# A change to a kernel

A Trainium2 kernel in Tile for eight cores. Each change is traced through the code before it is run; then its result is given, and at the end why.

## The inputs

From the reference program:

~~~python
kernel_name = 'mk_prb_d1_jaxref_r4_0bb327'
_drawn_inputs = setup_float32
def setup_float32(seed: int=0):
    np.random.seed(seed)
    _w = jnp.asarray
    def _L0_attn_setup():
        import jax, jax.numpy as jnp
        import numpy as np
        H = 16
        SEG = 512
        DIL = 8
        BLOCK_M = 64
        key = jax.random.key(0)
        k1, k2, k3 = jax.random.split(key, 3)
        B, M, D = (2, 2048, 256)
        x = jax.random.normal(k1, (B, M, D), dtype=jnp.float32)
        Wqkv = jax.random.normal(k2, (3 * D, D), dtype=jnp.float32) * 0.02
        Wout = jax.random.normal(k3, (D, D), dtype=jnp.float32) * 0.02
        return {'x': x, 'Wqkv': Wqkv, 'Wout': Wout}
    _L0_attn_in = _L0_attn_setup()
    def _L0_ffn_setup():
        import jax, jax.numpy as jnp
        import numpy as np
        HIDDEN = 256
        INTER = 1024
        key = jax.random.key(0)
        k1, k2, k3, k4, k5 = jax.random.split(key, 5)
        hidden_states = jax.random.normal(k1, (4, 512, HIDDEN), dtype=jnp.float32)
        W1 = jax.random.normal(k2, (HIDDEN, INTER), dtype=jnp.float32) * (1.0 / np.sqrt(HIDDEN))
        b1 = jax.random.normal(k3, (INTER,), dtype=jnp.float32) * 0.02
        W2 = jax.random.normal(k4, (INTER, HIDDEN), dtype=jnp.float32) * (1.0 / np.sqrt(INTER))
        b2 = jax.random.normal(k5, (HIDDEN,), dtype=jnp.float32) * 0.02
        return {'hidden_states': hidden_states, 'W1': W1, 'b1': b1, 'W2': W2, 'b2': b2}
    _L0_ffn_in = _L0_ffn_setup()
    _d = {'L0_attn_x': _L0_attn_in['x'], 'L0_attn_Wqkv': _L0_attn_in['Wqkv'], 'L0_attn_Wout': _L0_attn_in['Wout'], 'L0_ffn_W1': _L0_ffn_in['W1'], 'L0_ffn_b1': _L0_ffn_in['b1'], 'L0_ffn_W2': _L0_ffn_in['W2'], 'L0_ffn_b2': _L0_ffn_in['b2']}
    _x0 = _d['L0_attn_x']
    _d['L0_attn_x'] = jax.random.normal(jax.random.fold_in(jax.random.key(0), 1), (16, 1024, 256), dtype=_x0.dtype)
    del _x0
    return _d
def setup_float32(seed=0):
    import zlib
    import numpy as np
    out = dict(_drawn_inputs(seed))
    spreads = {}
    factors = {'L0_attn_Wqkv': 5.357, 'L0_attn_Wout': 5.332, 'L0_ffn_b1': 4.93, 'L0_ffn_b2': 3.541}
    for name, (base, spread) in spreads.items():
        noise = np.random.default_rng([zlib.crc32(name.encode()), seed]).standard_normal(out[name].shape)
        drawn = base * np.exp(spread * noise) if base else spread * noise
        out[name] = jnp.asarray(drawn.astype(out[name].dtype))
    for name, factor in factors.items():
        out[name] = (out[name] * factor).astype(out[name].dtype)
    return out
def setup_inputs():
    return {k: jnp.asarray(v).astype(jnp.bfloat16) for k, v in setup_float32(0).items()}
~~~

## The kernel

This version passes the check below.

~~~python
import numpy as np
import ml_dtypes
import concourse.bass as bass
import concourse.tile as tile
from concourse import mybir
from concourse.libnrt import ArmIdentity, get_dma_mask_from_physical
BF = mybir.dt.bfloat16
F32 = mybir.dt.float32
ACT = mybir.ActivationFunctionType
ALU = mybir.AluOpType
AX = mybir.AxisListType
NSEG = 4
NJ = 4
D = 256
INTER = 1024
PA = {ArmIdentity(k, n=128).logical: ArmIdentity(k, n=128).pa for k in range(128)}
ORDER = """
vbd:G warm:A bn_0_0:D bn_0_2:D rs_0_0:A wqt_0:P0 wqt_1:P1 xn_0_1:D rs_0_2:A xn_0_0:D wqe_1:A
xt_0_0:P2 xn_0_3:D xn_0_2:D wqe_0:A wqt_2:P3 bn_1_0:D xt_0_1:P1 xte_0_0:A b1t:P0 xte_0_1:A b1e:D
bn_1_2:D f1a_0_0:P2 wqe_2:A kk_0:P0 f1_0_6:P1 kke_0:A rs_1_0:G qq_0_1:P3 bn_2_0:D f1e_0_6:A
f1_0_0:P f1_0_2:P0 qqe_0_1:A f1_0_4:P1 f1e_0_0:A xn_1_3:G sc_0_1_0:P0 xn_1_1:D sc_0_1_1:P1
f1e_0_4:A f1_0_5:P3 xn_1_2:D xn_1_0:D f1e_0_2:A mx_0_1_0:D f1a_0_1:P2 rs_2_0:G xt_1:P1 f1e_0_5:A
qq_0_0:P0 xte_1:A mx_0_1_1:D rd_2_2:G f1_0_3:P3 f1_0_1:P xn_2_3:G qqe_0_0:A f1_1_1:P1 sb_0_1_0:D
f1e_0_1:A f1_1_5:P0 f1e_0_3:A xn_2_2:G f1_1_0:P2 sb_0_1_1:D f1e_1_1:A kk_1:P3 sc_0_0_1:P0
kke_1:A xn_2_1:G f1e_1_5:A f1_1_6:P1 bn_3_0:D f1e_1_0:A f1_1_2:P3 f1_1_4:P0 f1e_1_6:A xn_2_0:G
f1e_1_2:A sc_0_0_0:P1 f1e_1_4:D vv_0:P2 ex_0_1_0:A kb_1:G mx_0_0_1:D xt_2:P1 rd_2_1:G qq_1_0:P3
vve_0:A rs_3_0:G xte_2:A f1_1_7:P0 mx_0_0_0:D qq_1_1:P2 qqe_1_0:A f1_2_3:P1 sb_0_0_1:D xn_3_1:G
qqe_1_1:A qq_2_1:P3 f1e_2_3:A qq_2_0:P2 sb_0_0_0:D f1e_1_7:A xk_2:G sc_1_1_1:P0 qqe_2_0:A
kk_2:P1 xn_3_2:G vv_2:P0 qqe_2_1:A mx_1_1_1:D sc_1_1_0:P1 kke_2:A vve_2:A wot:P2 xn_3_3:G
ex_0_1_1:A f1_2_0:P3 mx_1_1_0:D f1_0_7:P1 woe:A f2_0_0_0:P0 rd_1_0:G sb_1_1_1:D f1e_0_7:A
f2_0_1_0:P kb_2:G ex_0_0_1:A f1_2_6:P2 xn_3_0:G sb_1_1_0:D f1_1_3:P1 f1e_2_0:A f2_0_1_1:P
f1e_2_6:A rd_1_1:G f1e_1_3:D sc_2_1_1:P0 sc_2_1_0:P1 ex_0_0_0:A xt_3:P3 rd_2_0:G mx_2_1_1:D
rd_3_3:G ad_0_1:P2 xte_3:A f1_2_5:P1 mx_2_1_0:D xk_1:G f2_0_0_1:P ln_0_1:A rd_3_2:G ad_0_0:P3
f1e_2_5:A sb_2_1_1:D f1_2_4:P2 rd_0_0:G ln_0_0:A an_0_0:P1 rd_2_3:G f1e_2_4:A sb_2_1_0:D
qq_3_1:P3 rd_1_3:G re_0_0:A f1_3_4:P2 rd_3_0:G qqe_3_1:A nm_0_0:D sc_1_0_1:P0 f1e_3_4:A xk_3:G
sc_1_0_0:P1 an_0_1:P3 mx_1_0_0:D re_0_1:A kk_3:P1 rd_0_3:G f2_0_2_0:P2 kke_3:A ex_1_1_1:A
f2_0_3_0:P rd_0_1:G mx_1_0_1:D f2_0_2_1:P kb_3:G ex_2_1_1:A f1_3_0:P1 rd_1_2:G nm_0_1:D
f2_0_3_1:P f1e_3_0:A rd_3_1:G sb_1_0_1:D op_0_1:P f1_2_2:P3 ex_1_1_0:A rd_0_2:G f1_3_1:P1
sb_1_0_0:D f1e_2_2:A op_0_0:P op_0_3:P op_0_2:P f1e_3_1:A fi_0_0:D vv_1:P3 ex_1_0_0:A
sc_2_0_0:P0 fi_0_1:D sc_2_0_1:P1 f2_1_0_0:P1 mx_2_0_0:D vve_1:A f2_1_0_1:P ex_1_0_1:A f1_2_1:P0
mx_2_0_1:D ad_1_1:P2 f1e_2_1:A ad_1_0:P3 f2_1_1_0:P ln_1_0:A sb_2_0_0:D qq_3_0:P0 re_1_0:A
f2_1_1_1:P ln_1_1:A sb_2_0_1:D an_1_0:P3 qqe_3_0:A f1_3_7:P2 re_1_1:A nm_1_0:D an_1_1:P0
f1e_3_7:A sc_3_1_1:P0 nm_1_1:D sc_3_1_0:P1 ex_2_0_0:A f2_1_2_0:P3 mx_3_1_0:D op_1_0:P f2_1_2_1:P
ex_2_1_0:A op_1_1:P mx_3_1_1:D f1_2_7:P2 ex_2_0_1:A f2_1_3_0:P fi_1_0:D f2_1_3_1:P f1e_2_7:A
sb_3_1_0:D ad_2_1:P0 ad_2_0:P1 an_2_1:P2 ln_2_0:A op_1_2:P sb_3_1_1:D op_1_3:P ln_2_1:A
f2_2_2_0:P1 re_2_1:A an_2_0:P0 fi_1_1:D sc_3_0_1:P1 re_2_0:A sc_3_0_0:P0 nm_2_1:D vv_3:P3
f2_2_2_1:P mx_3_0_0:D vve_3:A ex_3_1_0:A f1_3_2:P2 f2_2_0_0:P3 nm_2_0:D f1e_3_2:A f2_2_3_0:P
mx_3_0_1:D ex_3_1_1:A f2_2_3_1:P op_2_2:P f1_3_6:P0 sb_3_0_0:D op_2_3:P f1e_3_6:A ad_3_1:P2
fi_2_1:D f2_2_1_0:P ex_3_0_0:A op_2_1:P sb_3_0_1:D op_2_0:P f2_2_0_1:P ln_3_1:A f1_3_3:P0
ex_3_0_1:A f2_2_1_1:P f1e_3_3:D an_3_1:P1 re_3_1:A fi_2_0:D ad_3_0:P2 f1_3_5:P0 ln_3_0:A
nm_3_1:D an_3_0:P3 f1e_3_5:D re_3_0:A f2_3_2_0:P0 nm_3_0:D f2_3_2_1:P op_3_2:P f2_3_1_0:P2
fi_3_2:D f2_3_1_1:P op_3_1:P f2_3_3_0:P1 fi_3_1:D op_3_3:P f2_3_3_1:P f2_3_0_0:P1 fi_3_3:D
f2_3_0_1:P op_3_0:P fi_3_0:D
"""
PE_SUB = []
WARM = 7
F1_HALVES = [(0, 0), (0, 1)]
SPLIT = 2
STORES = """
own_0_0 own_0_1 own_0_2 own_0_3 recv_0 recv_1 recv_2 recv_3 own_1_0 own_1_1 recv_4 own_1_2
own_1_3 recv_5 recv_6 recv_7 own_2_2 own_2_3 recv_8 recv_9 own_2_0 own_2_1 recv_10 recv_11
own_3_2 own_3_1 recv_12 own_3_3 recv_13 own_3_0 recv_14 recv_15 recv_16
"""
PO_POOLS = "spsp"
def input_shard_spec():
    return {"L0_attn_x": (("core_a", "core_b", "hbm"), None, None)}
def kernel(tc, ins, outs):
    nc = tc.nc
    x, Wqkv, Wout = ins["L0_attn_x"], ins["L0_attn_Wqkv"], ins["L0_attn_Wout"]
    W1, b1, W2, b2 = ins["L0_ffn_W1"], ins["L0_ffn_b1"], ins["L0_ffn_W2"], ins["L0_ffn_b2"]
    out = outs[0]
    xv = x.rearrange("b t d -> (b t) d").rearrange("(s j p) d -> s p j d", s=NSEG, j=NJ, p=128)
    ov = out.rearrange("b t d -> (b t) d").rearrange(
        "(r s j p) d -> s j p r d", r=8, s=NSEG, j=NJ, p=128)
    ident_d = nc.inline_tensor(np.eye(128, dtype=ml_dtypes.bfloat16), name="ident_c")
    p = np.arange(128)
    mask_np = np.stack([((p // 16) % 2 == 0), ((p // 16) % 2 == 1)], axis=1).astype(np.float32)
    mask_d = nc.inline_tensor(mask_np, name="mask_c")
    with (
        tc.sbuf_pool(name="const", bufs=1) as cp,
        tc.sbuf_pool(name="persist", bufs=1) as pp,
        tc.sbuf_pool(name="work", bufs=2) as wp,
        tc.psum_pool(name="ps_sc", bufs=1) as ps_sc,
        tc.psum_pool(name="ps_p", bufs=1) as ps_p,
    ):
        xs = [pp.tile([128, NJ, D], BF, name=f"x{s}") for s in range(NSEG)]
        ident = cp.tile([128, 128], BF, name="ident")
        mask = cp.tile([128, 2], F32, name="mask")
        wqkv_raw = cp.tile([128, 6, D], BF, name="wqkv_raw")
        wout_raw = cp.tile([128, 2, D], BF, name="wout_raw")
        w1 = cp.tile([128, 2, INTER], BF, name="w1")
        w2 = cp.tile([128, 8, D], BF, name="w2")
        b1r = cp.tile([8, 128], BF, name="b1r")
        b2b = cp.tile([128, D], BF, name="b2b")
        wqkv_v = Wqkv.rearrange("(c p) d -> p c d", p=128)
        nc.sync.dma_start(out=xs[0][:, 0:2], in_=xv[0][:, 0:2])
        nc.scalar.dma_start(out=xs[0][:, 2:4], in_=xv[0][:, 2:4])
        nc.sync.dma_start(out=wqkv_raw[:, 0:2], in_=wqkv_v[:, 0:2])
        nc.scalar.dma_start(out=ident[:], in_=ident_d[:, :])
        for e in (2, 4):
            nc.sync.dma_start(out=wqkv_raw[:, e:e + 2], in_=wqkv_v[:, e:e + 2])
        nc.sync.dma_start(out=xs[1][:], in_=xv[1])
        nc.sync.dma_start(out=b1r[:], in_=b1.rearrange("(c p) -> c p", p=128))
        nc.sync.dma_start(out=mask[:], in_=mask_d[:, :])
        w1_v = W1.rearrange("(c p) i -> p c i", p=128)
        for i in (0, 512):
            nc.sync.dma_start(out=w1[:, :, i:i + 512], in_=w1_v[:, :, i:i + 512])
        nc.sync.dma_start(out=xs[2][:], in_=xv[2])
        nc.sync.dma_start(out=xs[3][:], in_=xv[3])
        nc.sync.dma_start(out=wout_raw[:], in_=Wout.rearrange("(c p) d -> p c d", p=128))
        nc.sync.dma_start(out=w2[:], in_=W2.rearrange("(c p) d -> p c d", p=128))
        nc.sync.dma_start(out=b2b[:], in_=b2[:].partition_broadcast(128))
        vbd = pp.tile([128, NSEG, 8, 32], BF, name="vbd")
        wqkvT = cp.tile([128, 2, 3 * D], BF, name="wqkvT")
        woutT = cp.tile([128, 2, D], BF, name="woutT")
        b1T = cp.tile([128, 8], F32, name="b1T")
        rx = pp.tile([128, NSEG, 7, NJ, D], BF, name="rx")
        def per_seg(pool, shape, dt, name):
            return [pool.tile(shape, dt, name=f"{name}{s}") for s in range(NSEG)]
        sts = per_seg(pp, [128, NJ, 6], F32, "st")
        mvs = per_seg(pp, [128, NJ, 2], F32, "mv")
        lnvs = per_seg(pp, [128, NJ], F32, "lnv")
        rstds = per_seg(pp, [128, NJ], F32, "rstd")
        xns = per_seg(pp, [128, NJ, D], BF, "xn")
        xnTs = per_seg(pp, [128, 2, 512], BF, "xnT")
        qTs = per_seg(pp, [128, 2, 512], BF, "qT")
        kbds = per_seg(pp, [128, 2, 2, 64], BF, "kbd")
        xbs = per_seg(pp, [128, NJ, D], F32, "xb")
        hTs = per_seg(pp, [128, 8, 512], BF, "hT")
        atTs = qTs
        ofs = xns
        live = {}
        czs = [pp.tile([128, 4, 32], BF, name=f"cz{k}") for k in range(2)] if PE_SUB else []
        wz = xns[NSEG - 1][:].rearrange("p a b -> p (a b)")[:, 0:512]
        mhalf = cp.tile([128, NJ], F32, name="mhalf")
        eps_ln = cp.tile([128, 1], F32, name="eps_ln")
        eps_den = cp.tile([128, 1], F32, name="eps_den")
        onesbd = cp.tile([128, 32], BF, name="onesbd")
        ws = per_seg(pp, [128, 8, 512], BF, "w")
        sds = [pp.tile([128, 1024], BF, name=f"sd{k}") for k in range(4 if PE_SUB else 5)]
        sds.append(wqkv_raw[:].rearrange("p a b -> p (a b)")[:, 0:1024])
        free_sd = list(range(len(sds)))
        def wtile(s):
            return ws[s]
        E = mybir.EngineType
        by_letter = {"P": nc.tensor, "A": nc.scalar, "D": nc.vector, "G": nc.gpsimd}
        banks = [ps_p.tile([128, 512], F32, name=f"p{k}") for k in range(4)]
        scs = [ps_sc.tile([128, 2, 512], F32, name=f"sc{k}") for k in range(2)]
        slot = [0]
        def bank(shape, dt):
            t = banks[slot[0]][:] if dt is F32 else banks[slot[0]][:].bitcast(dt)
            t = t[:, 0:int(np.prod(shape[1:]))]
            return t if len(shape) == 2 else t.rearrange("p (a b) -> p a b", a=shape[1])
        def copy(eng, dst, src):
            (nc.scalar.copy if eng is nc.scalar else nc.vector.tensor_copy)(dst, src)
        def xk(s, dc):
            return xnTs[s][:, dc].rearrange("p (k e) -> p k e", e=8)[:, :, 0]
        def u_warm(eng):
            nc.scalar.preload_act_table_set("natural_log_exp_and_others")
        def u_vbd(eng):
            nc.gpsimd.memset(vbd[:], 0.0)
            nc.gpsimd.memset(onesbd[:], 0.0)
            nc.gpsimd.memset(onesbd[0:64, 0:16], 1.0)
            nc.gpsimd.memset(onesbd[64:128, 16:32], 1.0)
            if PE_SUB:
                for cz in czs:
                    nc.gpsimd.memset(cz[:], 0.0)
        def u_wqt(eng, part):
            e0, e1 = ((0, 2), (2, 4), (4, 6))[part]
            pt = live["wq", part] = bank([128, 2, (e1 - e0) * 128], BF)
            for dc in range(2):
                for ec in range(e0, e1):
                    nc.tensor.transpose(pt[:, dc, (ec - e0) * 128:(ec - e0 + 1) * 128],
                                        wqkv_raw[:, ec, dc * 128:(dc + 1) * 128], ident[:])
        def u_wqe(eng, part):
            e0, e1 = ((0, 2), (2, 4), (4, 6))[part]
            copy(eng, wqkvT[:, :, e0 * 128:e1 * 128], live["wq", part][:])
        def u_b1t(eng):
            live["b1"] = bank([128, 8], BF)
            nc.tensor.transpose(live["b1"][:], b1r[:], ident[0:8, 0:8])
        def u_b1e(eng):
            copy(eng, b1T[:], live["b1"][:])
        def u_wot(eng):
            pt = live["wo"] = bank([128, 2, D], BF)
            for dc in range(2):
                for ec in range(2):
                    nc.tensor.transpose(pt[:, dc, ec * 128:(ec + 1) * 128],
                                        wout_raw[:, ec, dc * 128:(dc + 1) * 128], ident[:])
        def u_woe(eng):
            copy(eng, woutT[:], live["wo"][:])
        def u_bn(eng, s, a):
            b = a + 2 if s < 2 else NJ
            for j in range(a, b):
                nc.vector.bn_stats(sts[s][:, j, :], xs[s][:, j, :])
            for j in range(a, b):
                nc.vector.bn_aggr(mvs[s][:, j, :], sts[s][:, j, :])
        def u_rs(eng, s, a):
            b = a + 2 if s == 0 else NJ
            if eng is nc.scalar:
                nc.scalar.activation(lnvs[s][:, a:b], mvs[s][:, a:b, 1], ACT.Ln, bias=eps_ln[:])
                nc.scalar.activation(rstds[s][:, a:b], lnvs[s][:, a:b], ACT.Exp, scale=-0.5)
            else:
                nc.gpsimd.tensor_scalar(lnvs[s][:, a:b], mvs[s][:, a:b, 1], 1e-5, None, ALU.add)
                nc.gpsimd.tensor_tensor(rstds[s][:, a:b], lnvs[s][:, a:b], mhalf[:, a:b], ALU.pow)
        def u_xn(eng, s, j):
            eng.tensor_scalar(xns[s][:, j, :], xs[s][:, j, :], mvs[s][:, j, 0:1],
                              rstds[s][:, j:j + 1], ALU.subtract, ALU.mult)
        def u_rd(eng, s, j):
            nc.gpsimd.tensor_tensor(xbs[s][:, j, :], xs[s][:, j, :], b2b[:], ALU.add)
        def u_xt(eng, s, h=None):
            j0, j1 = (0, NJ) if h is None else (2 * h, 2 * h + 2)
            pt = live["xt", s, h] = bank([128, 2, (j1 - j0) * 128], BF)
            for j in range(j0, j1):
                for dc in range(2):
                    nc.tensor.transpose(pt[:, dc, (j - j0) * 128:(j - j0 + 1) * 128],
                                        xns[s][:, j, dc * 128:(dc + 1) * 128], ident[:])
        def u_xte(eng, s, h=None):
            dst = xnTs[s][:] if h is None else xnTs[s][:, :, h * 256:(h + 1) * 256]
            copy(eng, dst, live["xt", s, h][:])
        def u_kk(eng, s):
            pk = live["kk", s] = bank([128, 2, 64], F32)
            for c in range(2):
                for dc in range(2):
                    nc.tensor.matmul(pk[:, c, :], wqkvT[:, dc, D + c * 128:D + (c + 1) * 128],
                                     xk(s, dc), start=(dc == 0), stop=(dc == 1))
        def u_kke(eng, s):
            pk = live["kk", s]
            if s > 0:
                kr = live["kr", s] = wp.tile([128, 2, 64], BF, name="kr")
                copy(eng, kr[:], pk[:])
                return
            for h2 in range(2):
                if eng is nc.scalar:
                    eng.activation(kbds[s][:, :, h2, :], pk[:], ACT.Copy, scale=mask[:, h2:h2 + 1])
                else:
                    eng.tensor_scalar(kbds[s][:, :, h2, :], pk[:], mask[:, h2:h2 + 1], None, ALU.mult)
        def u_kb(eng, s):
            nc.gpsimd.tensor_tensor(kbds[s][:], live["kr", s][:].unsqueeze(2).broadcast_to([128, 2, 2, 64]),
                                    mask[:].unsqueeze(1).unsqueeze(3).broadcast_to([128, 2, 2, 64]), ALU.mult)
        def u_qq(eng, s, c):
            pq = live["qq", s, c] = bank([128, 512], F32)
            for dc in range(2):
                nc.tensor.matmul(pq[:], wqkvT[:, dc, c * 128:(c + 1) * 128], xnTs[s][:, dc, :],
                                 start=(dc == 0), stop=(dc == 1))
        def u_qqe(eng, s, c):
            copy(eng, qTs[s][:, c, :], live["qq", s, c][:])
        def u_xk(eng, s):
            live["xk", s] = wp.tile([128, 2, 128], BF, name="xk")
            for h2 in range(2):
                eng.tensor_copy(live["xk", s][:, :, 64 * h2:64 * h2 + 64],
                                xnTs[s][:].rearrange("p c (k e) -> p c k e", e=8)[:, :, :, 0])
        def u_vv(eng, s):
            pv = live["vv", s] = bank([128, 8, 32], F32)
            for dc in range(2):
                if s > 0:
                    nc.tensor.matmul(pv[:].rearrange("p a b -> p (a b)"), live["xk", s][:, dc, :],
                                     wqkvT[:, dc, 2 * D:3 * D], start=(dc == 0), stop=(dc == 1))
                    continue
                for h2 in range(2):
                    nc.tensor.matmul(pv[64 * h2:64 * h2 + 64].rearrange("p a b -> p (a b)"), xk(s, dc),
                                     wqkvT[:, dc, 2 * D:3 * D], start=(dc == 0), stop=(dc == 1))
        def u_vve(eng, s):
            pv = live["vv", s]
            copy(eng, vbd[0:64, s, :, 0:16], pv[0:64, :, 0:16])
            copy(eng, vbd[64:128, s, :, 16:32], pv[64:128, :, 16:32])
        def blocks(sc):
            return sc[:].rearrange("p h (n m) -> p (h n) m", m=64)
        def u_sc(eng, s, c, h):
            sc = live["sc", s, c, h] = scs[slot[0]]
            for k in range(2):
                rows = slice(64 * h + 32 * k, 64 * h + 32 * k + 32)
                nc.tensor.matmul(sc[:, k, :], kbds[s][rows, c].rearrange("p a b -> p (a b)"),
                                 qTs[s][rows, c, :], start=True, stop=(s, c, h) not in PE_SUB)
        def u_mx(eng, s, c, h):
            if (s, c, h) in PE_SUB:
                cm = live["mx", s, c, h] = czs[PE_SUB.index((s, c, h)) % 2]
                dst = cm[:, 2 * h:2 * h + 2, 0:8]
                src = live["sc", s, c, h][:].rearrange("p h (n m) -> p h n m", m=64)
            else:
                cm = live["mx", s, c, h] = wp.tile([128, 16], F32, name="cm", bufs=4)
                dst, src = cm[:], blocks(live["sc", s, c, h])
            nc.vector.tensor_reduce(dst, src, AX.X, ALU.max)
        def u_ct(eng, s, c, h):
            pt = live["ct", s, c, h] = bank([128, 128], BF)
            nc.tensor.transpose(pt[:], live["mx", s, c, h][:].rearrange("p a b -> p (a b)"), ident[:])
        def u_cte(eng, s, c, h):
            cT = live["cT", s, c, h] = wp.tile([128, 128], BF, name="cT", bufs=2)
            rows = slice(64 * h, 64 * h + 64)
            copy(eng, cT[rows, :], live["ct", s, c, h][rows, :])
        def u_cs(eng, s, c, h):
            for k in range(2):
                rows = slice(64 * h + 32 * k, 64 * h + 32 * k + 32)
                nc.tensor.matmul(live["sc", s, c, h][:, k, :], live["cT", s, c, h][rows, :], ind[rows, :],
                                 start=False, stop=True)
        def u_sb(eng, s, c, h):
            live["sd", s, c, h] = free_sd.pop(0)
            sd = live["sb", s, c, h] = sds[live["sd", s, c, h]]
            nc.vector.tensor_tensor(sd[:, 0:1024].rearrange("p (n m) -> p n m", m=64), blocks(live["sc", s, c, h]),
                                    live["mx", s, c, h][:].unsqueeze(2).broadcast_to([128, 16, 64]),
                                    ALU.subtract)
        def u_ex(eng, s, c, h):
            g = c * 4 + 2 * h
            src = (live["sc", s, c, h][:].rearrange("p k m -> p (k m)") if (s, c, h) in PE_SUB
                   else live["sb", s, c, h][:, 0:1024])
            nc.scalar.activation(wtile(s)[:, g:g + 2, :].rearrange("p a b -> p (a b)"), src, ACT.Exp, scale=0.25)
            if (s, c, h) not in PE_SUB:
                free_sd.append(live["sd", s, c, h])
        def u_an(eng, s, c):
            pn = live["an", s, c] = bank([128, 512], F32)
            for k in range(4):
                nc.tensor.matmul(pn[32 * k:32 * k + 32, :], vbd[:, s, 4 * c + k, :], wtile(s)[:, 4 * c + k, :],
                                 start=True, stop=True)
        def u_ad(eng, s, c):
            pd = live["ad", s, c] = bank([128, 512], F32)
            for k in range(4):
                nc.tensor.matmul(pd[32 * k:32 * k + 32, :], onesbd[:], wtile(s)[:, 4 * c + k, :],
                                 start=True, stop=True)
        def u_ln(eng, s, c):
            rec = live["re", s, c] = wp.tile([128, 512], F32, name="rec", bufs=3)
            nc.scalar.activation(rec[:], live["ad", s, c][:], ACT.Ln, bias=eps_den[:])
        def u_re(eng, s, c):
            rec = live["re", s, c]
            nc.scalar.activation(rec[:], rec[:], ACT.Exp, scale=-1.0)
        def u_nm(eng, s, c):
            nc.vector.tensor_tensor(atTs[s][:, c, :], live["an", s, c][:], live["re", s, c][:], ALU.mult)
        def f1_part(s, i, cols):
            for dc in range(2):
                nc.tensor.matmul(live["f1", s, i][:, cols], w1[:, dc, i * 128:(i + 1) * 128], xnTs[s][:, dc, cols],
                                 start=(dc == 0), stop=(dc == 1))
        def u_f1a(eng, s, i):
            live["f1", s, i] = bank([128, 512], F32)
            f1_part(s, i, slice(0, 256))
        def u_f1(eng, s, i):
            if (s, i) in F1_HALVES:
                f1_part(s, i, slice(256, 512))
                return
            live["f1", s, i] = bank([128, 512], F32)
            f1_part(s, i, slice(0, 512))
        def u_f1e(eng, s, i):
            ph = live["f1", s, i]
            if eng is nc.scalar:
                eng.activation(hTs[s][:, i, :], ph[:], ACT.Relu, bias=b1T[:, i:i + 1])
            else:
                eng.tensor_scalar(hTs[s][:, i, :], ph[:], b1T[:, i:i + 1], 0.0, ALU.add, ALU.max)
        def alone(s, j):
            return s == NSEG - 1
        def po(s, j):
            if alone(s, j):
                return live["po", s, j]
            return live["po", s, j // 2][:, j % 2, :]
        def group(s, j, n_mm):
            key = ("grp", s, j if alone(s, j) else j // 2)
            units_left = live.get(key, 3 if alone(s, j) else 6)
            first = key not in live
            live[key] = units_left - 1
            return [(first and k == 0, units_left == 1 and k == n_mm - 1) for k in range(n_mm)]
        def u_f2(eng, s, j, half):
            if half == 0 and alone(s, j):
                live["po", s, j] = (scs[slot[0]][:, 0, 0:D] if PO_POOLS[j] == "s"
                                    else bank([128, D], F32)[:])
            elif half == 0 and j % 2 == 0:
                live["po", s, j // 2] = bank([128, 2, D], F32)
            for k, (start, stop) in enumerate(group(s, j, 4)):
                i = 4 * half + k
                nc.tensor.matmul(po(s, j), hTs[s][:, i, j * 128:(j + 1) * 128], w2[:, i, :],
                                 start=start, stop=stop)
        def u_op(eng, s, j):
            for dc, (start, stop) in enumerate(group(s, j, 2)):
                nc.tensor.matmul(po(s, j), atTs[s][:, dc, j * 128:(j + 1) * 128], woutT[:, dc, :],
                                 start=start, stop=stop)
        def u_fi(eng, s, j):
            if s == NSEG - 1:
                nc.vector.tensor_tensor(ofs[s][:, j, :], po(s, j), xbs[s][:, j, :], ALU.add)
            else:
                js = slice(j * 2, j * 2 + 2)
                nc.vector.tensor_tensor(ofs[s][:, js, :], live["po", s, j][:], xbs[s][:, js, :], ALU.add)
        units = {k[2:]: f for k, f in list(locals().items()) if k.startswith("u_")}
        done = []
        with tc.manual_schedule(engines={E.PE, E.Activation, E.DVE, E.Pool}):
            nc.vector.memset(wz, 0.0)
            nc.gpsimd.memset(mhalf[:], -0.5)
            nc.gpsimd.memset(eps_ln[:], 1e-5)
            nc.gpsimd.memset(eps_den[:], 1e-10)
            pz = scs[0]
            def keep_warm(n):
                for k in range(n):
                    nc.tensor.matmul(pz[:, k % 2, :], wz[:, 0:128], wz, start=True, stop=True)
            keep_warm(WARM)
            for unit in ORDER.split():
                name, letter = unit.split(":")
                letter, slot[0] = letter[0], int(letter[1:] or 0)
                kind, *idx = name.split("_")
                units[kind](by_letter[letter], *map(int, idx))
                if name == "xt_0_1":
                    keep_warm(1)
                if kind == "fi":
                    done.append(tuple(map(int, idx)))
        pieces = []
        for n, (s, j) in enumerate(done):
            cuts = SPLIT if n == len(done) - 1 else 1
            for a in [j] if s == NSEG - 1 else [2 * j, 2 * j + 1]:
                for q in range(cuts):
                    pieces.append((s, a, q * 128 // cuts, (q + 1) * 128 // cuts))
        with tc.collective(replica_groups=[list(range(8))], shared_outs=[rx[:]], sems=len(pieces)) as cc:
            for arm in tc.SwitchCoreId([mybir.EngineType.Pool, mybir.EngineType.SP], n=128):
                r = arm.logical % 8
                base = arm.logical - r
                me = PA[arm.logical]
                if r == 0:
                    total = 0
                    for q in range(1, 8):
                        total += bin(get_dma_mask_from_physical(PA[base + q].phys, me.phys)).count("1")
                    cc.wait_entry_barrier(synchronizes=[rx[:]])
                    for store in STORES.split():
                        kind, *idx = store.split("_")
                        if kind == "own":
                            s, j = map(int, idx)
                            nc.sync.dma_start(out=ov[s, j][:, 0], in_=ofs[s][:, j])
                            continue
                        k = int(idx[0])
                        s, j, p0, p1 = pieces[k]
                        cc.wait_inc(cc.sems[k], total, acquire=[rx[p0:p1, s, :, j]])
                        nc.sync.dma_start(out=ov[s, j][p0:p1, 1:8], in_=rx[p0:p1, s, :, j])
                else:
                    dst = PA[base]
                    for k, (s, j, p0, p1) in enumerate(pieces):
                        cc.remote_dma(rx[p0:p1, s, r - 1, j], ofs[s][p0:p1, j], remote_sem=cc.sems[k],
                                      pid=dst.pnc, routing_id=dst.rid,
                                      dma_engine_mask=get_dma_mask_from_physical(me.phys, dst.phys))
~~~

## The check

Each version is built for the chip and then run in the instruction-level simulator with its race detector on. The run must end, and the outputs must be finite and agree with the reference within bounds. A version can fail by a data race, a semaphore race, a deadlock, NaN or inf, wrong values, a read of memory that it has not written, or a refusal by the build. The simulator fills memory that was never written with NaN and refuses most reads of bytes that still belong to an earlier tile. Tile gives a tile its slot at its first write; tiles of one tag take their slots in the order in which the code first writes them, while other ready work may be reordered; a deadlock over slots is found when the kernel is built.

## Change 1, to the kernel above

~~~diff
--- before.py
+++ after.py
@@ -15,51 +15,51 @@
 INTER = 1024
 PA = {ArmIdentity(k, n=128).logical: ArmIdentity(k, n=128).pa for k in range(128)}
 ORDER = """
-vbd:G warm:A bn_0_0:D bn_0_2:D rs_0_0:A wqt_0:P0 wqt_1:P1 xn_0_1:D rs_0_2:A xn_0_0:D wqe_1:A
-xt_0_0:P2 xn_0_3:D xn_0_2:D wqe_0:A wqt_2:P3 bn_1_0:D xt_0_1:P1 xte_0_0:A b1t:P0 xte_0_1:A b1e:D
-bn_1_2:D f1a_0_0:P2 wqe_2:A kk_0:P0 f1_0_6:P1 kke_0:A rs_1_0:G qq_0_1:P3 bn_2_0:D f1e_0_6:A
-f1_0_0:P f1_0_2:P0 qqe_0_1:A f1_0_4:P1 f1e_0_0:A xn_1_3:G sc_0_1_0:P0 xn_1_1:D sc_0_1_1:P1
-f1e_0_4:A f1_0_5:P3 xn_1_2:D xn_1_0:D f1e_0_2:A mx_0_1_0:D f1a_0_1:P2 rs_2_0:G xt_1:P1 f1e_0_5:A
-qq_0_0:P0 xte_1:A mx_0_1_1:D rd_2_2:G f1_0_3:P3 f1_0_1:P xn_2_3:G qqe_0_0:A f1_1_1:P1 sb_0_1_0:D
-f1e_0_1:A f1_1_5:P0 f1e_0_3:A xn_2_2:G f1_1_0:P2 sb_0_1_1:D f1e_1_1:A kk_1:P3 sc_0_0_1:P0
-kke_1:A xn_2_1:G f1e_1_5:A f1_1_6:P1 bn_3_0:D f1e_1_0:A f1_1_2:P3 f1_1_4:P0 f1e_1_6:A xn_2_0:G
-f1e_1_2:A sc_0_0_0:P1 f1e_1_4:D vv_0:P2 ex_0_1_0:A kb_1:G mx_0_0_1:D xt_2:P1 rd_2_1:G qq_1_0:P3
-vve_0:A rs_3_0:G xte_2:A f1_1_7:P0 mx_0_0_0:D qq_1_1:P2 qqe_1_0:A f1_2_3:P1 sb_0_0_1:D xn_3_1:G
-qqe_1_1:A qq_2_1:P3 f1e_2_3:A qq_2_0:P2 sb_0_0_0:D f1e_1_7:A xk_2:G sc_1_1_1:P0 qqe_2_0:A
-kk_2:P1 xn_3_2:G vv_2:P0 qqe_2_1:A mx_1_1_1:D sc_1_1_0:P1 kke_2:A vve_2:A wot:P2 xn_3_3:G
-ex_0_1_1:A f1_2_0:P3 mx_1_1_0:D f1_0_7:P1 woe:A f2_0_0_0:P0 rd_1_0:G sb_1_1_1:D f1e_0_7:A
-f2_0_1_0:P kb_2:G ex_0_0_1:A f1_2_6:P2 xn_3_0:G sb_1_1_0:D f1_1_3:P1 f1e_2_0:A f2_0_1_1:P
-f1e_2_6:A rd_1_1:G f1e_1_3:D sc_2_1_1:P0 sc_2_1_0:P1 ex_0_0_0:A xt_3:P3 rd_2_0:G mx_2_1_1:D
-rd_3_3:G ad_0_1:P2 xte_3:A f1_2_5:P1 mx_2_1_0:D xk_1:G f2_0_0_1:P ln_0_1:A rd_3_2:G ad_0_0:P3
-f1e_2_5:A sb_2_1_1:D f1_2_4:P2 rd_0_0:G ln_0_0:A an_0_0:P1 rd_2_3:G f1e_2_4:A sb_2_1_0:D
-qq_3_1:P3 rd_1_3:G re_0_0:A f1_3_4:P2 rd_3_0:G qqe_3_1:A nm_0_0:D sc_1_0_1:P0 f1e_3_4:A xk_3:G
-sc_1_0_0:P1 an_0_1:P3 mx_1_0_0:D re_0_1:A kk_3:P1 rd_0_3:G f2_0_2_0:P2 kke_3:A ex_1_1_1:A
-f2_0_3_0:P rd_0_1:G mx_1_0_1:D f2_0_2_1:P kb_3:G ex_2_1_1:A f1_3_0:P1 rd_1_2:G nm_0_1:D
-f2_0_3_1:P f1e_3_0:A rd_3_1:G sb_1_0_1:D op_0_1:P f1_2_2:P3 ex_1_1_0:A rd_0_2:G f1_3_1:P1
-sb_1_0_0:D f1e_2_2:A op_0_0:P op_0_3:P op_0_2:P f1e_3_1:A fi_0_0:D vv_1:P3 ex_1_0_0:A
-sc_2_0_0:P0 fi_0_1:D sc_2_0_1:P1 f2_1_0_0:P1 mx_2_0_0:D vve_1:A f2_1_0_1:P ex_1_0_1:A f1_2_1:P0
-mx_2_0_1:D ad_1_1:P2 f1e_2_1:A ad_1_0:P3 f2_1_1_0:P ln_1_0:A sb_2_0_0:D qq_3_0:P0 re_1_0:A
-f2_1_1_1:P ln_1_1:A sb_2_0_1:D an_1_0:P3 qqe_3_0:A f1_3_7:P2 re_1_1:A nm_1_0:D an_1_1:P0
-f1e_3_7:A sc_3_1_1:P0 nm_1_1:D sc_3_1_0:P1 ex_2_0_0:A f2_1_2_0:P3 mx_3_1_0:D op_1_0:P f2_1_2_1:P
-ex_2_1_0:A op_1_1:P mx_3_1_1:D f1_2_7:P2 ex_2_0_1:A f2_1_3_0:P fi_1_0:D f2_1_3_1:P f1e_2_7:A
-sb_3_1_0:D ad_2_1:P0 ad_2_0:P1 an_2_1:P2 ln_2_0:A op_1_2:P sb_3_1_1:D op_1_3:P ln_2_1:A
-f2_2_2_0:P1 re_2_1:A an_2_0:P0 fi_1_1:D sc_3_0_1:P1 re_2_0:A sc_3_0_0:P0 nm_2_1:D vv_3:P3
-f2_2_2_1:P mx_3_0_0:D vve_3:A ex_3_1_0:A f1_3_2:P2 f2_2_0_0:P3 nm_2_0:D f1e_3_2:A f2_2_3_0:P
-mx_3_0_1:D ex_3_1_1:A f2_2_3_1:P op_2_2:P f1_3_6:P0 sb_3_0_0:D op_2_3:P f1e_3_6:A ad_3_1:P2
-fi_2_1:D f2_2_1_0:P ex_3_0_0:A op_2_1:P sb_3_0_1:D op_2_0:P f2_2_0_1:P ln_3_1:A f1_3_3:P0
-ex_3_0_1:A f2_2_1_1:P f1e_3_3:D an_3_1:P1 re_3_1:A fi_2_0:D ad_3_0:P2 f1_3_5:P0 ln_3_0:A
-nm_3_1:D an_3_0:P3 f1e_3_5:D re_3_0:A f2_3_2_0:P0 nm_3_0:D f2_3_2_1:P op_3_2:P f2_3_1_0:P2
-fi_3_2:D f2_3_1_1:P op_3_1:P f2_3_3_0:P1 fi_3_1:D op_3_3:P f2_3_3_1:P f2_3_0_0:P1 fi_3_3:D
-f2_3_0_1:P op_3_0:P fi_3_0:D
+vbd:G warm:A bn_0_0:D bn_0_2:D rs_0_0:A wqt_0:P0 wqt_1:P1 xn_0_1:D rs_0_2:A xn_0_0:D wqe_0:A
+xt_0_0:P2 xn_0_2:D xn_0_3:D wqe_1:A bn_1_2:D xt_0_1:P3 xte_0_0:A wqt_2:P0 b1t:P1 xte_0_1:A
+bn_1_0:D f1a_0_0:P2 b1e:A wqe_2:A kk_0:P3 f1_0_5:P1 kke_0:D rs_1_0:G qq_0_1:P0 f1e_0_5:A
+bn_2_0:D f1_0_0:P f1_0_6:P3 qqe_0_1:A qq_0_0:P1 xn_1_2:G f1e_0_6:A sc_0_1_1:P0 qqe_0_0:A
+sc_0_1_0:P1 xn_1_1:D f1_0_7:P0 mx_0_1_0:D f1e_0_0:A xn_1_0:G f1_0_3:P3 f1e_0_7:A f1a_0_1:P1
+f1_0_4:P2 xn_1_3:D f1e_0_3:A mx_0_1_1:D rs_2_0:G xt_1:P0 f1e_0_4:A vv_0:P3 xte_1:A sb_0_1_0:D
+f1_0_2:P2 xn_2_0:G f1_0_1:P vve_0:A f1_1_6:P0 sb_0_1_1:D f1e_0_1:A xn_2_3:G kk_1:P3 f1e_0_2:A
+sc_0_0_0:P1 f1_1_3:P1 mx_0_0_0:D f1e_1_6:A qq_1_0:P2 xn_2_1:G kke_1:A f1e_1_3:A qq_1_1:P0
+bn_3_0:D ex_0_1_1:A f2_0_2_0:P3 xn_2_2:G sc_0_0_1:P0 qqe_1_1:A f1_1_0:P1 qqe_1_0:A mx_0_0_1:D
+rs_3_0:G xt_2:P0 f1e_1_0:A f1_1_5:P2 xte_2:A sb_0_0_0:D f1_1_7:P1 rd_2_3:G f2_0_2_1:P f1e_1_5:A
+kb_1:G sb_0_0_1:D f1_2_7:P0 f1e_1_7:A xn_3_1:G qq_2_0:P2 ex_0_0_0:A f1_2_1:P1 f1e_2_7:D rd_3_1:G
+ex_0_1_0:A sc_1_1_1:P1 qqe_2_0:D sc_1_1_0:P0 qq_2_1:P0 xn_3_0:G mx_1_1_0:D f1_1_1:P2 f1e_2_1:A
+f2_0_3_0:P qqe_2_1:A xn_3_2:G mx_1_1_1:D f1_2_0:P1 f1e_1_1:A f1_2_2:P0 ex_0_0_1:A rd_3_2:G
+sb_1_1_0:D f1_2_5:P2 xk_1:G f1e_2_0:A f2_0_3_1:P sb_1_1_1:D f1e_2_5:A xn_3_3:G sc_1_0_1:P0
+ad_0_0:P1 f1e_2_2:A f1_1_2:P2 mx_1_0_1:D ln_0_0:A rd_2_2:G wot:P0 f1e_1_2:A sc_1_0_0:P1 xk_2:G
+ad_0_1:P1 mx_1_0_0:D woe:A f1_2_4:P2 rd_3_3:G ln_0_1:A xt_3:P0 rd_2_0:G f1e_2_4:A sb_1_0_1:D
+kk_2:P1 kke_2:A xte_3:A f1_1_4:P2 kb_2:G sb_1_0_0:D f1_2_3:P1 rd_1_2:G f1e_1_4:A sc_2_0_1:P0
+rd_0_3:G f1e_2_3:A an_0_0:P0 mx_2_0_1:D an_0_1:P2 rd_3_0:G re_0_0:A sc_2_0_0:P1 f2_0_0_0:P1
+re_0_1:A rd_0_1:G nm_0_0:D f2_0_1_0:P ex_1_0_1:A rd_1_0:G nm_0_1:D qq_3_1:P0 xk_3:G mx_2_0_0:D
+ex_1_1_0:A op_0_3:P op_0_1:P rd_0_0:G f1_3_1:P2 qqe_3_1:A sb_2_0_1:D rd_0_2:G f2_0_1_1:P
+ex_1_0_0:A f2_0_0_1:P rd_1_3:G sb_2_0_0:D op_0_2:P f1e_3_1:A rd_1_1:G qq_3_0:P0 ex_1_1_1:A
+op_0_0:P rd_2_1:G f1_2_6:P2 fi_0_1:D qqe_3_0:A sc_2_1_1:P0 fi_0_0:D sc_2_1_0:P1 ad_1_0:P3
+f1e_2_6:A mx_2_1_1:D ad_1_1:P0 vv_1:P1 ln_1_0:A f2_1_0_0:P2 vve_1:A mx_2_1_0:D f1_3_5:P3
+ln_1_1:A f2_1_0_1:P f1e_3_5:A f1_3_4:P1 sb_2_1_1:D re_1_0:A kk_3:P0 f2_1_2_0:P3 f1e_3_4:A
+sb_2_1_0:D f2_1_3_0:P kke_3:A re_1_1:A kb_3:G an_1_1:P1 ex_2_1_1:A an_1_0:P0 nm_1_1:D
+sc_3_1_0:P0 sc_3_0_1:P1 f2_1_1_0:P nm_1_0:D ex_2_1_0:A f1_3_0:P1 mx_3_1_0:D f2_1_1_1:P f1e_3_0:A
+ad_2_1:P0 mx_3_0_1:D ex_2_0_0:A op_1_1:P op_1_0:P f1_3_7:P1 ln_2_1:A sb_3_1_0:D op_1_3:P
+f1e_3_7:A f2_1_2_1:P f1_3_2:P0 ex_2_0_1:A sb_3_0_1:D f2_1_3_1:P f1e_3_2:A vv_2:P1 fi_1_0:D
+op_1_2:P vve_2:A sc_3_0_0:P0 re_2_1:A fi_1_1:D sc_3_1_1:P1 ad_2_0:P0 an_2_1:P1 mx_3_1_1:D
+ln_2_0:A an_2_0:P2 f2_2_2_0:P3 re_2_0:A f2_2_3_0:P nm_2_1:D ex_3_1_0:A f2_2_0_0:P0 sb_3_1_1:D
+f2_2_0_1:P f2_2_1_0:P nm_2_0:D ex_3_1_1:A f2_2_1_1:P mx_3_0_0:D op_2_0:P op_2_1:P ex_3_0_1:A
+ad_3_1:P1 fi_2_0:D f2_2_2_1:P ln_3_1:A op_2_3:P sb_3_0_0:D f1_3_3:P2 re_3_1:A op_2_2:P vv_3:P0
+f1e_3_3:D f2_2_3_1:P ex_3_0_0:A f1_3_6:P1 fi_2_1:D vve_3:A ad_3_0:P2 f1e_3_6:D an_3_0:P0
+ln_3_0:A an_3_1:P3 f2_3_3_0:P1 nm_3_1:D re_3_0:A f2_3_2_0:P1 nm_3_0:D f2_3_2_1:P op_3_2:P
+op_3_3:P fi_3_2:D f2_3_3_1:P f2_3_0_0:P0 fi_3_3:D f2_3_0_1:P op_3_0:P f2_3_1_0:P2 fi_3_0:D
+op_3_1:P f2_3_1_1:P fi_3_1:D
 """
 PE_SUB = []
 WARM = 7
 F1_HALVES = [(0, 0), (0, 1)]
 SPLIT = 2
 STORES = """
-own_0_0 own_0_1 own_0_2 own_0_3 recv_0 recv_1 recv_2 recv_3 own_1_0 own_1_1 recv_4 own_1_2
-own_1_3 recv_5 recv_6 recv_7 own_2_2 own_2_3 recv_8 recv_9 own_2_0 own_2_1 recv_10 recv_11
-own_3_2 own_3_1 recv_12 own_3_3 recv_13 own_3_0 recv_14 recv_15 recv_16
+own_0_2 own_0_3 own_0_0 own_0_1 recv_0 recv_1 recv_2 recv_3 own_1_0 own_1_1 own_1_2 own_1_3
+recv_4 recv_5 recv_6 recv_7 own_2_0 own_2_1 recv_8 own_2_2 own_2_3 recv_9 recv_10 recv_11
+own_3_2 own_3_3 recv_12 own_3_0 recv_13 own_3_1 recv_14 recv_15 recv_16
 """
 PO_POOLS = "spsp"
 def input_shard_spec():
@@ -226,7 +226,7 @@
         def u_kke(eng, s):
             pk = live["kk", s]
             if s > 0:
-                kr = live["kr", s] = wp.tile([128, 2, 64], BF, name="kr")
+                kr = live["kr", s] = xns[s][:, 1, 0:128].rearrange("p (a b) -> p a b", a=2)
                 copy(eng, kr[:], pk[:])
                 return
             for h2 in range(2):
@@ -245,7 +245,7 @@
         def u_qqe(eng, s, c):
             copy(eng, qTs[s][:, c, :], live["qq", s, c][:])
         def u_xk(eng, s):
-            live["xk", s] = wp.tile([128, 2, 128], BF, name="xk")
+            live["xk", s] = xns[s][:, 0, :].rearrange("p (a b) -> p a b", a=2)
             for h2 in range(2):
                 eng.tensor_copy(live["xk", s][:, :, 64 * h2:64 * h2 + 64],
                                 xnTs[s][:].rearrange("p c (k e) -> p c k e", e=8)[:, :, :, 0])
~~~

### Trace

1. The hunks, in order.
 - `ORDER` is rewritten. It decides per-engine order, PSUM slots (`p0`-`p3`, `sc0`/`sc1`), tags `cm` (4 buffers) and `rec` (3), the `free_sd` list, and the engine of some units (`kke_0`, `qqe_2_0`, `f1e_2_7` to DVE, `b1e` to ACT).
 - `STORES` is rewritten: own/receive order on SP, indices into `pieces`, and `cc.sems`.
 - `u_kke` for s > 0: `kr` moves from a `wp` tile to `xns[s][:, 1, 0:128]`, viewed as [128,2,64].
 - `u_xk`: `xk` moves from a `wp` tile to `xns[s][:, 0, :]`, viewed as [128,2,128].

2. Producers in the first trips. `rs_0_0:A` follows both `bn_0_*`; `xn_0_1`, `xn_0_0` follow it, and `xt_0_0` comes after. `xn_0_2`, `xn_0_3` follow `rs_0_2`, then `xt_0_1`. For s=1 the normalisations 2,1,0,3 all precede `xt_1`; s=2 has 0,3,1,2 before `xt_2`; s=3 has 1,0,2,3 before `xt_3`. `b1e` precedes `f1e_0_5`, and `wqe_0/1/2` precede `qq_0_1`, `kk_0`, `vv_0`. No unit reads an unwritten value here.

3. Does any bank get a new owner before its reader? Early trips:
 - p0: `wqt_0`/`wqe_0`, `wqt_2`/`wqe_2`, `qq_0_1`/`qqe_0_1`, `f1_0_7`/`f1e_0_7`, `xt_1`/`xte_1`, `f1_1_6`.
 - p1: `wqt_1`/`wqe_1`, `b1t`/`b1e`, `f1_0_5`/`f1e_0_5`, `qq_0_0`/`qqe_0_0`, then `f1a_0_1` held to `f1_0_1` and `f1e_0_1`, then `f1_1_3`.
 - p2: `xt_0_0`/`xte_0_0`, `f1a_0_0` held through `f1_0_0` to `f1e_0_0`, then `f1_0_4`, `f1_0_2`, `qq_1_0`.
 - p3: `xt_0_1`/`xte_0_1`, `kk_0`/`kke_0`, `f1_0_6`, `f1_0_3`, `vv_0`, `kk_1`/`kke_1`, then `f2_0_2_0`.
 Every reader precedes the next owner. In the halved f1, the second start clears bits only; the Trainium skill's PSUM page says the data stay, so columns 0-255 survive.

4. Middle trip. p3 holds `po(0,1)` from `f2_0_2_0` to `fi_0_1`; no P3 unit lies between, the next being `ad_1_0:P3` after `fi_0_1`. p1 carries `f1_2_3`/`f1e_2_3`, then `f2_0_0_0` until `fi_0_0`, then `vv_1`. p0 and p2 carry `an_0_0`, `an_0_1`; `nm_0_0` precedes `qq_3_1:P0` and `nm_0_1` precedes `f1_3_1:P2`. In s=1, p2 holds `f2_1_0_0` to `fi_1_0` and p3 holds `f2_1_2_0` to `fi_1_1`. Meanwhile p0/p1 serve `kk_3`, `f1_3_4`, `an_1_1`, `an_1_0`, `f1_3_0`, `ad_2_1`, `f1_3_7`, `f1_3_2`, `vv_2`, each read before reuse.

5. Last trips. p0 holds `f2_2_0_0` until `fi_2_0`, then `vv_3`/`vve_3`, then `an_3_0`. p3 holds `f2_2_2_0` until `fi_2_1`, then `an_3_1`/`nm_3_1`. p2: `an_2_0`/`nm_2_0`, `f1_3_3`, `ad_3_0`/`ln_3_0`, `f2_3_1_0`. p1: `ad_3_1`/`ln_3_1`, `f1_3_6`/`f1e_3_6`, `f2_3_3_0`. With `PO_POOLS = "spsp"`, `f2_3_2_0:P1` takes sc1 and `f2_3_0_0:P0` takes sc0. The last scores there, `sc_3_1_1` and `sc_3_0_0`, were consumed by `sb_3_1_1` and `sb_3_0_0`. All banks close.

6. Score tiles. sc0 owners: 011, 001, 110, 101, 201, 211, 310, 300. sc1 owners: 010, 000, 111, 100, 200, 210, 301, 311. Each `sb` precedes the next `sc` on that tile; for example `sb_2_0_1` and `sb_2_0_0` both precede `sc_2_1_1:P0` and `sc_2_1_0:P1`. The `keep_warm(1)` after `xt_0_1` writes sc0 before `sc_0_1_1`.

7. Are the accumulation groups complete? s=0 pair 1: `f2_0_2_0`, `f2_0_2_1`, `f2_0_3_0`, `f2_0_3_1`, `op_0_3`, `op_0_2` = 6. Pair 0: `f2_0_0_0` opens, `op_0_0` is sixth. s=1 pair 0 ends in `op_1_0`, pair 1 in `op_1_2`; s=2 pair 0 in `op_2_1`, pair 1 in `f2_2_3_1`. For s=3 each has three units and opens with its half 0. Every pair opens with the even j, half 0, so `live["po", ...]` exists. The second j finds cleared bits and overwrites, as the PSUM page describes for later groups at disjoint columns.

8. Inputs of those groups. `f2_0_2_0` reads hT 0..3 after `f1e_0_2`, and `f2_0_2_1` follows `f1e_0_4`..`f1e_0_7`. `f2_1_0_1` follows `f1e_1_4`; `f2_2_0_1` follows `f1e_2_6`; the s=3 set follows `f1e_3_6`. Each `an` follows its `vve`, each `ad` its two `ex`, each `nm` its `re`, each `op` both `nm`. `nm` overwrites `qTs` only after every `sc` of that segment and c. Every `fi` follows its `rd`.

9. Could tags deadlock? `cm`: at most two score tiles are outstanding, so the fifth maximum, `mx_1_1_0`, comes after `sb_0_1_0` on DVE. `rec`: the fourth is `ln_1_1`, needing `nm_0_0`, already earlier; `ln_2_1` needs `nm_0_1`, `ln_2_0` needs `nm_1_1`, `ln_3_1` needs `nm_1_0`, `ln_3_0` needs `nm_2_1`, all earlier.

10. `free_sd` starts 0..5. Pops 0,1; `ex_0_1_1` returns 1; pops 2,3; returns 2,0,3; then 4,5,1,2 for segment 1. `ex_1_0_1` and `ex_1_1_0` return 1,4 before `sb_2_0_1` pops 0. The list never empties. Slot 5 aliases `wqkv_raw`, whose last reads (`wqt_2`) are far earlier.

11. The `xk` alias: is live data in `xns[s][:, 0]` destroyed? Its input, xn block 0, is last read by `xt_s`. `xk_1`, `xk_2`, `xk_3` follow `xt_1`, `xt_2`, `xt_3` and the matching `xte`. The reader is `live["xk", s][:, dc, :]` in `vv_s`. The next writer of the block is `fi`: `vv_1` precedes `fi_1_0`, `vv_2` precedes `fi_2_0`, `vv_3` precedes `fi_3_0`. Both h2 halves fill all 128 columns for both c. Program order is right and Tile adds the cross-engine waits from overlapping accesses.

12. The `kr` alias lies in block 1, disjoint from `xk`. `kke_1`, `kke_2`, `kke_3` follow their `xt`; `kb_1`, `kb_2`, `kb_3` follow `kke` and precede `fi_1_0`, `fi_2_0`, `fi_3_1`. The [128,2,64] view is unit-step bf16 and fully written before `kb` reads it. For s=3, `wz` covers blocks 0 and 1 of `xns[3]`; its last read is the `keep_warm(1)` after `xt_0_1`, well before `xn_3_1`.

13. Operand legality. Both views are SBUF, partition dim 0 untouched; `xk` is a 128-column stationary operand. GpSimd touches only SBUF in `xk` and `kb`. `kke_0:D` reads one PSUM tensor and a [128,1] fp32 scalar, and writes bf16 to SBUF. `b1e:A` copies PSUM to an SBUF fp32 tile. All fit the engine access table.

14. Stores. `done` is 0_1, 0_0, 1_0, 1_1, 2_0, 2_1, 3_2, 3_3, 3_0, 3_1. Pieces: 0-3 = blocks 2,3,0,1 of s=0; 4-7, 8-11 in order; 12, 13, 14 = 3_2, 3_3, 3_0; 15, 16 = halves of 3_1. That is 17 pieces, semaphores 0..16, and `recv_0`..`recv_16` appear once each. All 16 own stores appear once. Senders do not wait on the receiver's stores, so SP order forms no cycle. `fi` is the final writer of every `ofs` block sent.

15. Weighing: no fault found. The riskiest new access is `xk_3` in the output block of `xns[3]`, held until `vv_3:P0` late in the order; it closes because `fi_3_0:D` comes after `vv_3`. The remaining doubt is some slip in the long order. Forecast: it passes.

Verdict before the run: it passes the check (chance of passing: 93 in 100).

### Result

The version passed the check.

## Why change 1 passed

A near version deadlocked:

~~~text
concourse.bass_interp.DeadlockException: Deadlock detected!
Tile xk_572 (needed by I-573, InstTensorCopy from kernel.py::250) is waiting for a slot of tag 'xk' (without tag= or offset=, a tile's tag is its name) of pool 'work' (bufs=2); all of that tag's slots are held by xk_465, xk_497.
If the tiles on a line above must be live at the same time, raise bufs= for their tag or give some of them another tag.
Core 0, ins I-574, InstTensorCopy from kernel.py::250 deadlocked waiting for instruction I-573, InstTensorCopy from kernel.py::250 to start in instruction I-574
[cut]
~~~

From that version to this one:

~~~diff
--- before.py
+++ after.py
@@ -227,5 +227,5 @@
             pk = live["kk", s]
             if s > 0:
-                kr = live["kr", s] = wp.tile([128, 2, 64], BF, name="kr")
+                kr = live["kr", s] = xns[s][:, 1, 0:128].rearrange("p (a b) -> p a b", a=2)
                 copy(eng, kr[:], pk[:])
                 return
@@ -246,5 +246,5 @@
             copy(eng, qTs[s][:, c, :], live["qq", s, c][:])
         def u_xk(eng, s):
-            live["xk", s] = wp.tile([128, 2, 128], BF, name="xk")
+            live["xk", s] = xns[s][:, 0, :].rearrange("p (a b) -> p a b", a=2)
             for h2 in range(2):
                 eng.tensor_copy(live["xk", s][:, :, 64 * h2:64 * h2 + 64],
~~~

The easiest place to break was the lifetime of `xk`. In this `ORDER`, `xk_1:G`, `xk_2:G` and `xk_3:G` all come before the first reader `vv_1`, with `vv_2` later still, so three must be live at once.

As a `wp` tile of tag `xk` with `bufs=2`, the third had no slot. The message says so: xk_572 waits, xk_465 and xk_497 hold both. The code closes the cycle (engine order as in `ORDER`; this chain is read, not printed): `xk_3` needs `vv_1` done. `vv_1:P1` needs bank p1, held by `f2_0_0_0` until `fi_0_0:D`. That needs `rd_0_0:G`, which sits behind `xk_3` on Pool.

`xns[s][:, 0, :]` gives each segment its own bytes. They are free once `xt_s` has read them, and stay so until `fi`. For s=3, `xt_3` precedes `xk_3`, and `vv_3` precedes `fi_3_0`. Every dependence thus points forward in `ORDER`.

In the original kernel the two-slot tag was enough: `xk_2` was read by `vv_2` before `xk_1` and `xk_3` were written. The deciding rule, that a tag holds only `bufs` live tiles, comes from the message and the code.

On a chip. No chip run of this version is shown, and a pass in the simulator leaves that open.

The trace in hindsight. Steps 11 and 12 decided it: the new views follow their `xt`, and `xk` is read before `fi` overwrites it. The recount agrees on the bank and score owners, the `rec` and `free_sd` sequences, the groups, and the 17 pieces. Step 9 checked the remaining tags for deadlock but did not ask what the old two-slot `xk` tag would have done under the new order; the near version answers that. The pass settles the doubt in step 15 about a slip in the long order, for the simulator.

To carry over. When a change reorders units, count how many tiles of one tag are written before the first reader in the new order, and compare with `bufs`. When a tile becomes a view of another buffer, check that buffer's last reader before and next writer after.
